# A change to a kernel

A Trainium2 kernel in Tile for eight cores. Each change is traced through the code before it is run; then its result is given, and at the end why.

## The inputs

From the reference program:

~~~python
kernel_name = 'mk_seq_postln_d1_jaxref_r8_26aad3'
_drawn_inputs = setup_float32
def setup_float32(seed: int=0):
    np.random.seed(seed)
    _w = jnp.asarray
    def _L0_attn_setup():
        import jax, jax.numpy as jnp
        import numpy as np
        import math
        NUM_HEADS = 8
        D_HEAD = 128
        DEPTH = 1
        LAMBDA_INIT = 0.8 - 0.6 * math.exp(-0.3 * DEPTH)
        EPS = 1e-05
        key = jax.random.key(0)
        ks = jax.random.split(key, 10)
        B, N, D = (2, 256, 128)
        s = 0.02
        return {'X': jax.random.normal(ks[0], (B, N, D), jnp.float32), 'Wq': jax.random.normal(ks[1], (2 * D_HEAD * NUM_HEADS, D), jnp.float32) * s, 'Wk': jax.random.normal(ks[2], (2 * D_HEAD * NUM_HEADS, D), jnp.float32) * s, 'Wv': jax.random.normal(ks[3], (2 * D_HEAD * NUM_HEADS, D), jnp.float32) * s, 'Wo': jax.random.normal(ks[4], (D, 2 * D_HEAD * NUM_HEADS), jnp.float32) * s, 'lambda_q1': jax.random.normal(ks[5], (NUM_HEADS, D_HEAD), jnp.float32) * 0.1, 'lambda_k1': jax.random.normal(ks[6], (NUM_HEADS, D_HEAD), jnp.float32) * 0.1, 'lambda_q2': jax.random.normal(ks[7], (NUM_HEADS, D_HEAD), jnp.float32) * 0.1, 'lambda_k2': jax.random.normal(ks[8], (NUM_HEADS, D_HEAD), jnp.float32) * 0.1, 'rms_scale': jnp.ones((2 * D_HEAD,), jnp.float32)}
    _L0_attn_in = _L0_attn_setup()
    def _L0_ffn_setup():
        import jax, jax.numpy as jnp
        import numpy as np
        NUM_EXPERTS = 8
        EXPERT_CAPACITY = 2.0
        key = jax.random.key(0)
        k1, k2, k3, k4 = jax.random.split(key, 4)
        B, T, C, H, E = (4, 512, 128, 512, NUM_EXPERTS)
        x = jax.random.normal(k1, (B, T, C), jnp.float32)
        gate_w = jax.random.normal(k2, (C, E), jnp.float32) * 0.02
        w1 = jax.random.normal(k3, (E, C, H), jnp.float32) * 0.02
        w2 = jax.random.normal(k4, (E, H, C), jnp.float32) * 0.02
        return {'x': x, 'gate_w': gate_w, 'w1': w1, 'w2': w2}
    _L0_ffn_in = _L0_ffn_setup()
    _d = {'L0_attn_X': _L0_attn_in['X'], 'L0_attn_Wq': _L0_attn_in['Wq'], 'L0_attn_Wk': _L0_attn_in['Wk'], 'L0_attn_Wv': _L0_attn_in['Wv'], 'L0_attn_Wo': _L0_attn_in['Wo'], 'L0_attn_lambda_q1': _L0_attn_in['lambda_q1'], 'L0_attn_lambda_k1': _L0_attn_in['lambda_k1'], 'L0_attn_lambda_q2': _L0_attn_in['lambda_q2'], 'L0_attn_lambda_k2': _L0_attn_in['lambda_k2'], 'L0_attn_rms_scale': _L0_attn_in['rms_scale'], 'L0_ffn_gate_w': _L0_ffn_in['gate_w'], 'L0_ffn_w1': _L0_ffn_in['w1'], 'L0_ffn_w2': _L0_ffn_in['w2']}
    _x0 = _d['L0_attn_X']
    _d['L0_attn_X'] = jax.random.normal(jax.random.fold_in(jax.random.key(0), 1), (2, 1024, 128), dtype=_x0.dtype)
    del _x0
    return _d
def setup_float32(seed=0):
    import zlib
    import numpy as np
    out = dict(_drawn_inputs(seed))
    spreads = {'L0_attn_rms_scale': (1.0, 0.2)}
    factors = {'L0_attn_lambda_k2': 3.025, 'L0_ffn_gate_w': 5.373, 'L0_ffn_w1': 4.805, 'L0_ffn_w2': 4.739}
    for name, (base, spread) in spreads.items():
        noise = np.random.default_rng([zlib.crc32(name.encode()), seed]).standard_normal(out[name].shape)
        drawn = base * np.exp(spread * noise) if base else spread * noise
        out[name] = jnp.asarray(drawn.astype(out[name].dtype))
    for name, factor in factors.items():
        out[name] = (out[name] * factor).astype(out[name].dtype)
    return out
def setup_inputs():
    return {k: jnp.asarray(v).astype(jnp.bfloat16) for k, v in setup_float32(0).items()}
~~~

## The kernel

This version passes the check below. Parts that the changes do not touch are left out, as marked.

~~~python
import math
import concourse.bass as bass
from concourse import mybir
from concourse.libnrt import PhysicalAddress, get_dma_mask_from_physical, logical_to_physical_core_id
from concourse.masks import make_identity
F32 = mybir.dt.float32
F16 = mybir.dt.float16
BF = mybir.dt.bfloat16
ALU = mybir.AluOpType
ACTF = mybir.ActivationFunctionType
ENG = mybir.EngineType
LAMBDA_INIT = 0.8 - 0.6 * math.exp(-0.3)
SCALE = 1.0 / math.sqrt(128.0)
EPS = 1e-5
GROUP = [list(range(8))]
ROUNDS = 4
CAND = 32
S_MIN = 1.0
S_MAX = 32768.0
def input_shard_spec():
    return {"L0_attn_X": ("core_a", None, None)}
def kernel(tc, ins, outs):
    nc = tc.nc
    with tc.manual_schedule(engines={ENG.PE, ENG.Activation, ENG.DVE, ENG.Pool, ENG.SP}):
        kernel_body(tc, nc, ins, outs)
def kernel_body(tc, nc, ins, outs):
    X = ins["L0_attn_X"]
    out = outs[0]
    with tc.sbuf_pool(name="cst", bufs=1) as cst, tc.sbuf_pool(name="work", bufs=3) as work:
        wqo = cst.tile([128, 2, 128], BF, name="wqo")
        wko = cst.tile([128, 2, 128], BF, name="wko")
        wvo = cst.tile([128, 2, 128], BF, name="wvo")
        woo = cst.tile([128, 128, 2], BF, name="woo")
        wq0 = cst.tile([128, 2, 128], BF, name="wq0")
        wk0 = cst.tile([128, 2, 128], BF, name="wk0")
        xk = cst.tile([128, 8, 128], BF, name="xk")
        w1 = cst.tile([128, 8, 512], BF, name="w1")
        w2 = cst.tile([128, 8, 4, 128], BF, name="w2")
        gw = cst.tile([128, 8], BF, name="gw")
        gs = cst.tile([128, 2], BF, name="gs")
        lam4 = cst.tile([8, 4, 128], BF, name="lam4")
        Wq, Wk, Wv, Wo = (ins["L0_attn_W" + c] for c in "qkvo")
        pairs = "(p j) d -> p j d"
        z = cst.tile([128, 2, 128], F32, name="z")
        warm = cst.tile([128, 512], BF, name="warm")
        idb = cst.tile([128, 128], BF, name="idb")
        nc.sync.dma_start(out=wq0[:], in_=Wq[0:256, :].rearrange(pairs, j=2))
        nc.scalar.dma_start(out=wk0[:], in_=Wk[0:256, :].rearrange(pairs, j=2))
        nc.sync.dma_start(out=xk[:], in_=X[0].rearrange("(p t) d -> p t d", t=8))
        nc.vector.memset(warm[:], 0.0)
        make_identity(nc, idb[:])
        nc.scalar.preload_act_table_set("natural_log_exp_and_others")
        pid_sp = nc.sync.partition_id()
        pid_act = nc.scalar.partition_id()
        hrow = bass.ds(pid_sp * 256, 256)
        hrow_act = bass.ds(pid_act * 256, 256)
        nc.sync.dma_start(out=wqo[:], in_=Wq[hrow, :].rearrange(pairs, j=2))
        nc.sync.dma_start(out=wko[:], in_=Wk[hrow, :].rearrange(pairs, j=2))
        nc.scalar.dma_start(out=woo[:], in_=Wo[:, hrow_act].rearrange("d (p j) -> d p j", j=2))
        nc.scalar.dma_start(out=wvo[:], in_=Wv[hrow_act, :].rearrange(pairs, j=2))
        nc.gpsimd.dma_start(out=gw[:], in_=ins["L0_ffn_gate_w"][:, :])
        nc.gpsimd.dma_start(out=gs[:], in_=ins["L0_attn_rms_scale"].rearrange("(p j) -> p j", j=2))
        for i, n in enumerate(("lambda_q1", "lambda_k1", "lambda_q2", "lambda_k2")):
            nc.sync.dma_start(out=lam4[:, i], in_=ins["L0_attn_" + n][:, :])
        idf = cst.tile([128, 128], F32, name="idf")
        idh = cst.tile([128, 136], F16, name="idh")
        onesf = cst.tile([128, 128], F32, name="onesf")
        onesb = cst.tile([128, 128], BF, name="onesb")
        onesh = cst.tile([128, 128], F16, name="onesh")
        mhalf = cst.tile([128, 2], F32, name="mhalf")
        epst = cst.tile([128, 1], F32, name="epst")
        xk1 = cst.tile([128, 8, 130], BF, name="xk1")
# ... lines 73 to 78 left out
        ci = cst.tile([128, CAND], mybir.dt.int32, name="ci")
        cand = cst.tile([128, ROUNDS, CAND], F32, name="cand")
        step = cst.tile([128, ROUNDS, CAND], F32, name="step")
        nc.vector.tensor_copy(idf[:], idb[:])
        nc.vector.tensor_copy(idh[:, 0:128], idb[:])
        nc.gpsimd.tensor_copy(xk1[:, 0:4, 0:128], xk[:, 0:4])
        nc.gpsimd.tensor_copy(xk1[:, 4:8, 0:128], xk[:, 4:8])
        nc.gpsimd.iota(ci[:], [[1, CAND]], base=1, channel_multiplier=0)
        for r in range(ROUNDS):
            nc.gpsimd.tensor_scalar(cand[:, r], ci[:], float(CAND) ** -(r + 1), None, op0=ALU.mult)
            nc.gpsimd.memset(step[:, r], float(CAND) ** -(r + 1))
        allo = cst.tile([128, 2, 2, 4, 128], BF, name="allo")
        nc.gpsimd.memset(allo[:], 0.0)
        xoT = cst.tile([128, 256], BF, name="xoT")
        xT = cst.tile([128, 8, 128], BF, name="xT")
        M0 = cst.tile([128, 256], F16, name="M0")
        ownM = cst.tile([128, 256], F16, name="ownM")
        ownG = cst.tile([128, 264], F16, name="ownG")
        allM = cst.tile([128, 8, 256], F16, name="allM")
        allG = cst.tile([128, 8, 264], F16, name="allG")
        QT = cst.tile([128, 8, 512], F16, name="QT")
        nlam = cst.tile([128, 8], F32, name="nlam")
        acc = cst.tile([128, 2, 136], F32, name="acc")
        gsf = cst.tile([128, 2], F32, name="gsf")
        gwc = cst.tile([128, 8], F32, name="gwc")
        gwl = cst.tile([128, 8], F16, name="gwl")
        woT = cst.tile([128, 2, 136], F16, name="woT")
        rall = cst.tile([128, 8, 2, 2], F32, name="rall")
        okc = cst.tile([128, 1], F32, name="okc")
        flag = cst.tile([1, 1], mybir.dt.int32, name="flag")
        pid = nc.vector.partition_id()
        pid_pool = nc.gpsimd.partition_id()
        own_x = xk[:].rearrange("p (j c) d -> p j c d", j=2)[:, :, bass.ds(pid % 4, 1)].rearrange("p j o d -> p j (o d)")
        x1 = cst.tile([128, 2, 128], F32, name="x1")
        x1b = cst.tile([128, 2, 128], BF, name="x1b")
        x1T = cst.tile([128, 256], BF, name="x1T")
        p = cst.tile([128, 2, 8], F32, name="p")
        pall = cst.tile([128, 8, 16], F32, name="pall")
        tall = cst.tile([128, 8, 2], F32, name="tall")
        wm = cst.tile([128, 2, 8], F32, name="wm")
        st = cst.tile([128, 2, 6], F32, name="st")
        mv = cst.tile([128, 2, 2], F32, name="mv")
        rstd = cst.tile([128, 2], F32, name="rstd")
        fin = cst.tile([128, 2, 128], BF, name="fin")
        def rstd_of(j):
            nc.scalar.activation(rstd[:, j : j + 1], mv[:, j, 1:2], ACTF.Ln, bias=epst[:])
            nc.scalar.activation(rstd[:, j : j + 1], rstd[:, j : j + 1], ACTF.Exp, scale=-0.5)
        mxn = cst.tile([128, 2], F32, name="mxn")
        gd = cst.tile([128, 2, 8], F32, name="gd")
        se = cst.tile([128, 2], F32, name="se")
        pe = cst.tile([128, 2, 8], F32, name="pe")
        def gate_max():
            nc.vector.tensor_reduce(mxn[:], acc[:, :, 128:136], axis=mybir.AxisListType.X, op=ALU.max)
        def gate_sub():
            nc.vector.tensor_tensor(
                gd[:], acc[:, :, 128:136], mxn[:].unsqueeze(2).to_broadcast([128, 2, 8]), op=ALU.subtract
            )
        def gate_exp(j):
            a = dict(accum_out=se[:, 1:2]) if j == 1 else {}
            nc.scalar.activation(pe[:, j], gd[:, j], ACTF.Exp, scale=rstd[:, j : j + 1], **a)
            if j == 0:
                x1b_of(0)
                nc.vector.tensor_reduce(se[:, 0:1], pe[:, 0], axis=mybir.AxisListType.X, op=ALU.add)
        def x1b_of(j):
            nc.vector.tensor_scalar(
                x1b[:, j], acc[:, j, 0:128], mv[:, j, 0:1], rstd[:, j : j + 1], op0=ALU.subtract, op1=ALU.mult
            )
            nc.tensor.transpose(x1p[j][:], x1b[:, j], idb[:])
        def x1T_of(j):
            nc.vector.tensor_copy(x1T[:, j * 128 : j * 128 + 128], x1p[j][:])
        def gate_p():
            nc.vector.reciprocal(se[:], se[:])
            nc.vector.tensor_tensor(p[:], pe[:], se[:].unsqueeze(2).to_broadcast([128, 2, 8]), op=ALU.mult)
        EARLY = 3
        hps = {}
        py = []
        hts = {}
        def f1_mm(e, j):
            if (e, j) not in hps:
                pool, tag = (py[0], "Y") if py and (e, j) == (EARLY, 0) else (ph, "h")
                hps[e, j] = pool.tile([128, 4, 128], F32, tag=tag, name="h")
            for k in range(4):
                nc.tensor.matmul(
                    hps[e, j][:, k], lhsT=w1[:, e, bass.ds(k, 128, 4)], rhs=x1T[:, j * 128 : j * 128 + 128],
                    start=True, stop=True,
                )
        def f1_gelu(e, j):
            hts[e, j] = work.tile([128, 4, 128], BF, tag="hT", bufs=16, name="hT")
            nc.scalar.activation(hts[e, j][:], hps[e, j][:], ACTF.Gelu)
        def norm(rs, lam, us, js, P):
# ... lines 169 to 171 left out
            for j in js:
                t1[j] = work.tile([128, 128], F32, tag="t1%d" % j, name="t1")
                nc.vector.tensor_scalar(
                    t1[j][:], us[j][:, 1, 0:128], rs[:, j, 1:2], lam, op0=ALU.mult, op1=ALU.mult
                )
            for j in js:
                nc.vector.scalar_tensor_tensor(
                    out=P[:, j], in0=us[j][:, 0, 0:128], scalar=rs[:, j, 0:1], in1=t1[j][:],
                    op0=ALU.mult, op1=ALU.add,
                )
        def safe_attention():
            with tc.sbuf_pool(name="fb", bufs=1) as fb, tc.psum_pool(name="fp", bufs=1) as fp:
                nc.scalar.preload_act_table_set("natural_log_exp_and_others")
                xTf = fb.tile([128, 8, 128], F32, name="xTf")
                xoTf = fb.tile([128, 256], F32, name="xoTf")
                nc.vector.tensor_copy(xTf[:], xT[:])
                nc.vector.tensor_copy(xoTf[:], xoT[:])
                nc.vector.tensor_copy(acc[:, :, 0:128], own_x)
                t = fp.tile([128, 2, 8], F32, tag="a", name="fg")
# ... lines 191 to 195 left out
                with tc.For_i(0, 8, 1) as h:
                    rows = bass.ds(h * 256, 256)
                    wq = fb.tile([128, 2, 128], BF, tag="wq", name="wq")
                    wk = fb.tile([128, 2, 128], BF, tag="wk", name="wk")
                    nc.sync.dma_start(out=wq[:], in_=Wq[rows, :].rearrange("(m p) d -> p m d", m=2))
                    nc.sync.dma_start(out=wk[:], in_=Wk[rows, :].rearrange("(m p) d -> p m d", m=2))
                    us = fb.tile([128, 2, 2, 129], F32, tag="us", name="us")
                    with tc.For_i(0, 2, 1) as m:
                        wqm = fb.tile([128, 128], BF, tag="wqm", name="wqm")
                        wkm = fb.tile([128, 128], BF, tag="wkm", name="wkm")
                        nc.vector.tensor_copy(wqm[:], wq[:, bass.ds(m, 1)].rearrange("p o d -> p (o d)"))
                        nc.vector.tensor_copy(wkm[:], wk[:, bass.ds(m, 1)].rearrange("p o d -> p (o d)"))
                        Mf = fb.tile([128, 128], F32, tag="Mf", name="Mf")
                        Qf = fb.tile([128, 128], F32, tag="Qf", name="Qf")
                        t = fp.tile([128, 128], F32, tag="a", name="fm")
                        nc.tensor.matmul(t[:], lhsT=wqm[:], rhs=wkm[:], start=True, stop=True)
                        nc.vector.tensor_copy(Mf[:], t[:])
                        with tc.For_i(0, 2, 1) as j:
                            xj = fb.tile([128, 128], F32, tag="xj", name="xj")
                            nc.vector.tensor_copy(xj[:], xoTf[:, bass.ds(j * 128, 128)])
                            t = fp.tile([128, 128], F32, tag="a", name="fq")
                            nc.tensor.matmul(t[:], lhsT=Mf[:], rhs=xj[:], start=True, stop=True)
                            nc.vector.tensor_copy(Qf[:], t[:])
                            s = fp.tile([128, 2, 512], F32, tag="s", name="fs")
# ... lines 220 to 224 left out
                            mx = fb.tile([128, 1], F32, tag="mx", name="mx")
                            e = fb.tile([128, 8, 128], F16, tag="e", name="fe")
                            eT = fb.tile([128, 8, 128], F16, tag="eT", name="feT")
                            sv = s[:].rearrange("p k n -> p (k n)")
                            nc.vector.tensor_reduce(mx[:], sv, axis=mybir.AxisListType.X, op=ALU.max)
                            nc.vector.tensor_scalar(mx[:], mx[:], -SCALE, None, op0=ALU.mult)
                            nc.scalar.activation(
                                e[:].rearrange("p t q -> p (t q)"), sv, ACTF.Exp, scale=SCALE, bias=mx[:]
                            )
                            t = fp.tile([128, 8, 128], F16, tag="a", name="fet")
# ... lines 235 to 237 left out
                            u = fp.tile([128, 129], F32, tag="a", name="fu")
                            for k in range(8):
                                nc.tensor.matmul(
                                    u[:], lhsT=eT[:, k], rhs=xk1[:, k, 0:129], start=(k == 0), stop=(k == 7)
                                )
                            nc.vector.tensor_copy(us[:, bass.ds(j, 1), bass.ds(m, 1)].rearrange("p o m f -> p (o m f)"), u[:])
                    P = fb.tile([128, 2, 128], F16, tag="P", name="fP")
                    PT = fb.tile([128, 2, 128], F16, tag="PT", name="fPT")
                    ss = fb.tile([128, 2], F32, tag="ss", name="fss")
                    junk = fb.tile([128, 128], F32, tag="junk", name="fjunk")
                    rs = fb.tile([128, 2, 2], F32, tag="rs", name="frs")
                    lam = fb.tile([128, 1], F32, tag="lam", name="flam")
                    nc.vector.tensor_copy(lam[:], nlam[:, bass.ds(h, 1)])
                    norm(rs, lam[:], [us[:, j] for j in range(2)], (0, 1), P)
                    t = fp.tile([128, 2, 128], F16, tag="a", name="ftp")
# ... lines 253 to 255 left out
                    for j in range(2):
                        gn = fp.tile([128, 264], F32, tag="a", name="fgn")
                        nc.tensor.matmul(
                            gn[:], lhsT=PT[:, j], rhs=allG[:, bass.ds(h, 1)].rearrange("p o f -> p (o f)"),
                            start=True, stop=True,
                        )
                        nc.vector.tensor_tensor_reduce(
                            out=junk[:], in0=gn[:, 0:128], in1=P[:, j], scale=1.0 / 256, scalar=EPS,
                            op0=ALU.mult, op1=ALU.add, accum_out=ss[:, j : j + 1],
                        )
                        nc.scalar.activation(ss[:, j : j + 1], ss[:, j : j + 1], ACTF.Ln)
                        nc.scalar.activation(ss[:, j : j + 1], ss[:, j : j + 1], ACTF.Exp, scale=-0.5)
                        nc.vector.scalar_tensor_tensor(
                            out=acc[:, j], in0=gn[:, 128:264], scalar=ss[:, j : j + 1], in1=acc[:, j],
                            op0=ALU.mult, op1=ALU.add,
                        )
                for j in range(2):
# ... lines 273 to 285 left out
                nc.scalar.preload_act_table_set("gelu_and_others")
        with tc.psum_pool(name="pS", bufs=3) as pS, tc.psum_pool(name="pU", bufs=3) as pU, tc.psum_pool(
            name="pM", bufs=1
        ) as pM:
            def misc(shape, dt, tag="mA", name="misc"):
                return pM.tile(shape, dt, tag=tag, name=name)
            def heat(n, cols=256):
                t = pU.tile([128, 512], F32, tag="U", name="heat") if cols == 256 else misc([128, 512], F32, "mB")
                for _ in range(n):
                    nc.tensor.matmul(t[:, 0:cols], lhsT=warm[:, 0:128], rhs=warm[:, 0:cols], start=True, stop=True)
            def maps(dst, wq, wk):
                ts = [misc([128, 128], F32, tag=tag, name="pmap") for tag in ("mA", "mB")]
                for j in range(2):
                    for m in range(2):
                        nc.tensor.matmul(
                            ts[m][:], lhsT=wq[m * 64 : m * 64 + 64, j], rhs=wk[m * 64 : m * 64 + 64, j],
                            start=(j == 0), stop=(j == 1),
                        )
                nc.scalar.copy(dst[:, 0:128], ts[0][:])
                nc.vector.tensor_copy(dst[:, 128:256], ts[1][:])
            def own_maps():
                maps(ownM, wqo, wko)
            def own_gate():
                nc.vector.tensor_copy(gsf[:], gs[:])
                t = misc([128, 8], F32, tag="mB", name="pgm")
                nc.tensor.matmul(t[:], lhsT=onesb[:], rhs=gw[:], start=True, stop=True)
                nc.vector.scalar_tensor_tensor(
                    out=gwc[:], in0=t[:], scalar=-1.0 / 128, in1=gw[:], op0=ALU.mult, op1=ALU.add
                )
                nc.vector.tensor_copy(idh[:, 128:136], gwc[:])
            def own_wo():
                t = misc([128, 2, 136], F32, tag="mA", name="pwo")
                for j in range(2):
                    nc.tensor.matmul(t[:, j], lhsT=woo[:, :, j], rhs=idh[:], start=True, stop=True)
                for j in range(2):
                    nc.vector.tensor_scalar(
                        woT[:, j], t[:, j], gsf[:, j : j + 1], 1.0 - LAMBDA_INIT, op0=ALU.mult, op1=ALU.mult
                    )
            def own_gn():
                t = misc([128, 264], F32, tag="mB", name="pgn")
                for j in range(2):
                    nc.tensor.matmul(t[:, 0:128], lhsT=wvo[:, j], rhs=wvo[:, j], start=(j == 0), stop=(j == 1))
                for j in range(2):
                    nc.tensor.matmul(t[:, 128:264], lhsT=wvo[:, j], rhs=woT[:, j], start=(j == 0), stop=(j == 1))
                nc.vector.tensor_copy(ownG[:], t[:])
            pid_pe = nc.tensor.partition_id()
            heat(5)
            maps(M0, wq0, wk0)
            heat(2)
            own_gate()
            tq = pS.tile([128, 2, 128], BF, tag="S", name="pxo")
            for j in range(2):
                nc.tensor.transpose(
                    tq[:, j], xk[:, bass.ds(pid_pe % 4 + 4 * j, 1), :].rearrange("p o d -> p (o d)"), idb[:]
                )
            nc.vector.tensor_copy(xoT[:], tq[:].rearrange("p j q -> p (j q)"))
            def emit_q(h, src):
                if h == 0:
                    for m, eng in ((0, nc.scalar.copy), (1, nc.vector.tensor_copy)):
                        t = misc([128, 256], F32, tag="mA" if m == 0 else "mB", name="pq0")
                        nc.tensor.matmul(
                            t[:], lhsT=src[:, m * 128 : m * 128 + 128], rhs=xoT[:], start=True, stop=True
                        )
                        eng(QT[:, h, m * 256 : m * 256 + 256], t[:])
                    return
                t = pS.tile([128, 512], F32, tag="S", name="pq")
                for m in range(2):
                    nc.tensor.matmul(
                        t[:, m * 256 : m * 256 + 256], lhsT=src[:, m * 128 : m * 128 + 128], rhs=xoT[:],
                        start=True, stop=True,
                    )
                nc.vector.tensor_copy(QT[:, h], t[:])
            tk = [pS.tile([128, 4, 128], BF, tag="S", name="pxk") for _ in range(2)]
            for k in range(4):
                nc.tensor.transpose(tk[0][:, k], xk[:, k], idb[:])
            nc.scalar.copy(xT[:, 0:2], tk[0][:, 0:2])
            emit_q(0, M0)
            nc.scalar.copy(xT[:, 2:4], tk[0][:, 2:4])
            own_maps()
            for k in range(4):
                nc.tensor.transpose(tk[1][:, k], xk[:, 4 + k], idb[:])
            nc.vector.tensor_copy(xT[:, 4:8], tk[1][:])
            ls = cst.tile([8, 2], F32, name="ls")
            le = cst.tile([8, 2], F32, name="le")
            def lam_a():
                pr = work.tile([8, 128], F32, name="pr")
                for i in range(2):
                    nc.vector.tensor_tensor_reduce(
                        out=pr[:], in0=lam4[:, 2 * i], in1=lam4[:, 2 * i + 1], scale=1.0, scalar=0.0,
                        op0=ALU.mult, op1=ALU.add, accum_out=ls[:, i : i + 1],
                    )
                nc.scalar.activation(le[:], ls[:], ACTF.Exp)
                nc.vector.tensor_tensor(gwl[:], gwc[:], idh[:, 128:136], op=ALU.subtract)
            def lam_b():
                nl8 = cst.tile([8, 1], F32, name="nl8")
                nc.vector.scalar_tensor_tensor(
                    out=nl8[:], in0=le[:, 1:2], scalar=-LAMBDA_INIT, in1=le[:, 0:1], op0=ALU.add, op1=ALU.subtract
                )
                dl = cst.tile([8, 8], F32, name="dl")
                nc.vector.tensor_scalar(dl[:], idf[0:8, 0:8], nl8[:], None, op0=ALU.mult)
                t = misc([128, 3, 8], F32, name="plam")
                nc.tensor.matmul(t[:, 0], lhsT=onesf[0:8, :], rhs=dl[:], start=True, stop=True)
                for j in range(2):
                    for k, g in enumerate((idh[:, 128:136], gwl[:])):
                        nc.tensor.matmul(
                            t[:, 1 + j], lhsT=xoT[:, j * 128 : j * 128 + 128], rhs=g, start=(k == 0), stop=(k == 1),
                        )
                nc.vector.tensor_copy(nlam[:], t[:, 0])
                nc.vector.tensor_copy(acc[:, :, 128:136], t[:, 1:3])
                nc.vector.tensor_copy(acc[:, :, 0:128], own_x)
            U = {}
            E = {}
            PP = {}
            def qk(i):
                h, kt = divmod(i, 8)
                s = pS.tile([128, 512], F32, tag="S", name="S")
                if h < 7:
                    nc.tensor.matmul(s[:], lhsT=xT[:, kt], rhs=QT[:, h], start=True, stop=True)
                else:
                    j, u = divmod(kt, 4)
                    qv = QT[:, h].rearrange("p (m j q) -> p m j q", m=2, j=2)[:, :, j]
                    for k in range(2):
                        nc.tensor.matmul(
                            s[:, k * 256 : k * 256 + 256].rearrange("p (m q) -> p m q", m=2),
                            lhsT=xT[:, 2 * u + k], rhs=qv, start=True, stop=True,
                        )
                e = work.tile([128, 4, 128], F16, tag="E", bufs=8, name="E")
                nc.scalar.activation(e[:].rearrange("p a q -> p (a q)"), s[:], ACTF.Exp, scale=SCALE)
                E[i] = e
            def pv(i):
                h, kt = divmod(i, 8)
                if kt == 0:
                    U[h] = [pU.tile([128, 2, 129], F32, tag="U", name="U") for _ in range(2)]
                e = E.pop(i)
                if h < 7:
                    todo = [(j, m, kt, m * 2 + j) for j in range(2) for m in range(2)]
                else:
                    j, u = divmod(kt, 4)
                    todo = [(j, m, 2 * u + k, k * 2 + m) for k in range(2) for m in range(2)]
                for j, m, k, a in todo:
                    nc.tensor.matmul(
                        U[h][j][:, m], lhsT=e[:, a], rhs=xk1[:, k, 0:129],
                        start=(k == 0 and m == 0), stop=(k == 7 and m == 1), skip_group_check=True,
                    )
            def us_copy(h):
                us = work.tile([128, 2, 2, 129], F32, tag="us", name="us")
                for j in range(2):
                    nc.vector.tensor_copy(us[:, j], U[h][j][:])
                PP[h] = [us]
            def post_norm(h):
                P = work.tile([128, 2, 128], F16, tag="P", name="P")
                norm(rall[:, h], nlam[:, h : h + 1], [PP[h][0][:, j] if h < 6 else U[h][j][:] for j in range(2)], (0, 1), P)
                PP[h] = [P]
            def post_t(h):
                P = PP[h][0]
                tp = misc([128, 2, 128], F16, tag="mA", name="tp")
                for j in range(2):
                    nc.tensor.transpose(tp[:, j], P[:, j], idh[:, 0:128])
                PT = work.tile([128, 2, 128], F16, tag="PT", name="PT")
                nc.scalar.copy(PT[:], tp[:])
                PP[h].append(PT)
            def post_gn(h):
                P, PT = PP[h]
                ss = work.tile([128, 2], F32, tag="ss", name="ss")
                gns = []
                for j in range(2):
                    gn = misc([128, 264], F32, tag="mA" if j == 0 else "mB", name="gn")
                    nc.tensor.matmul(gn[:], lhsT=PT[:, j], rhs=allG[:, h], start=True, stop=True)
                    gns.append(gn)
                for j in range(2):
                    junk = work.tile([128, 128], F32, tag="junk", name="junk")
                    nc.vector.tensor_tensor_reduce(
                        out=junk[:], in0=gns[j][:, 0:128], in1=P[:, j], scale=1.0 / 256, scalar=EPS,
                        op0=ALU.mult, op1=ALU.add, accum_out=ss[:, j : j + 1],
                    )
                r = work.tile([128, 2], F32, tag="r", name="r")
                nc.gpsimd.tensor_tensor(r[:], ss[:], mhalf[:], op=ALU.pow)
                PP[h] = [gns, r]
            def post_acc(h):
                gns, r = PP[h]
                for j in range(2):
                    nc.vector.scalar_tensor_tensor(
                        out=acc[:, j], in0=gns[j][:, 128:264], scalar=r[:, j : j + 1], in1=acc[:, j],
                        op0=ALU.mult, op1=ALU.add,
                    )
            P7 = work.tile([128, 2, 128], F16, tag="P", name="P")
            PT7 = work.tile([128, 2, 128], F16, tag="PT", name="PT")
            ss7 = work.tile([128, 2], F32, tag="ss", name="ss")
            r7 = work.tile([128, 2], F32, tag="r", name="r")
            gn7 = {}
            def last_norm(j):
                norm(rall[:, 7], nlam[:, 7:8], [U[7][k][:] for k in range(2)], (j,), P7)
            def last_t(j):
                tp = pS.tile([128, 128], F16, tag="S", name="tp7")
                nc.tensor.transpose(tp[:], P7[:, j], idh[:, 0:128])
                nc.scalar.copy(PT7[:, j], tp[:])
            def last_gn(j):
                gn = gn7[j] = pS.tile([128, 264], F32, tag="S", name="gn7")
                nc.tensor.matmul(gn[:], lhsT=PT7[:, j], rhs=allG[:, 7], start=True, stop=True)
            def last_ss(j):
                junk = work.tile([128, 128], F32, tag="junk", name="junk")
                nc.vector.tensor_tensor_reduce(
                    out=junk[:], in0=gn7[j][:, 0:128], in1=P7[:, j], scale=1.0 / 256, scalar=EPS,
                    op0=ALU.mult, op1=ALU.add, accum_out=ss7[:, j : j + 1],
                )
            def last_r(j):
                nc.scalar.activation(r7[:, j : j + 1], ss7[:, j : j + 1], ACTF.Ln)
                nc.scalar.activation(r7[:, j : j + 1], r7[:, j : j + 1], ACTF.Exp, scale=-0.5)
            def last_acc(j):
                nc.vector.scalar_tensor_tensor(
                    out=acc[:, j], in0=gn7[j][:, 128:264], scalar=r7[:, j : j + 1], in1=acc[:, j],
                    op0=ALU.mult, op1=ALU.add,
                )
            NT = 64
            LAG = 3
            for i in range(NT):
                h, kt = divmod(i, 8)
                qk(i)
                if i == 0:
                    own_wo()
                if i == 2:
                    own_gn()
                    with tc.collective(replica_groups=GROUP, shared_outs=[allM[:], allG[:]], sems=2) as cc:
                        rm, rg = cc.sems
                        cc.remote_dma_broadcast_einops(allM[:], ownM[:], remote_sem=rm, repeat="R p f -> S p R f")
                        cc.remote_dma_broadcast_einops(allG[:], ownG[:], remote_sem=rg, repeat="R p f -> S p R f")
                        cc.wait_inc(rm, 16, acquire=[allM[:]])
                        cc.wait_inc(rg, 16, acquire=[allG[:]])
                if i == 7:
                    lam_a()
                if i == 9:
                    lam_b()
                if i >= LAG:
                    pv(i - LAG)
                if 1 <= h < 7:
# ... lines 521 to 548 left out
                if i == 12:
                    nc.vector.memset(w1[0:1, 0, 0:1], 0.0)
                    nc.vector.memset(w2[0:1, 0, 0, 0:1], 0.0)
                    nc.sync.dma_start(out=w1[:], in_=ins["L0_ffn_w1"].rearrange("e c h -> c e h"))
                    nc.sync.dma_start(out=w2[:], in_=ins["L0_ffn_w2"].rearrange("e (p k) c -> p e k c", k=4))
            post_gn(6)
            pv(NT - 3)
# ... lines 556 to 558 left out
            last_gn(0)
            heat(5)
            last_norm(1)
            last_t(1)
            last_ss(0)
            last_r(0)
            heat(2)
            last_gn(1)
            post_acc(6)
            okr = work.tile([128, 32], F32, name="okr")
            rv = rall[:].rearrange("p h j m -> p (h j m)")
            nc.vector.tensor_scalar(okr[:], rv, 1.0 / S_MAX, None, op0=ALU.is_ge)
            nc.vector.scalar_tensor_tensor(
                out=okr[:], in0=rv, scalar=1.0 / S_MIN, in1=okr[:], op0=ALU.is_le, op1=ALU.mult, accum_out=okc[:]
            )
            okp = misc([1, 1], F32, tag="mA", name="okp")
            nc.tensor.matmul(okp[:], lhsT=okc[:], rhs=onesf[:, 0:1], start=True, stop=True)
            last_ss(1)
            last_r(1)
            last_acc(0)
            nc.vector.tensor_scalar(flag[:], okp[:], 128 * 32 - 0.5, None, op0=ALU.is_lt)
            nc.vector.bn_stats(st[:, 0], acc[:, 0, 0:128])
            heat(9, 512)
            last_acc(1)
            unsafe = nc.values_load(flag[0:1, 0:1], min_val=0, max_val=1)
        with tc.psum_pool(name="ph", bufs=3, reuse_waits="tile") as ph:
            with tc.psum_pool(name="pX", bufs=1) as pX:
                x1p = [pX.tile([128, 128], BF, name="x1p%d" % j) for j in range(2)]
# ... lines 587 to 612 left out
                name="py", bufs=3, reuse_waits="tile"
            ) as pool_y:
                py.append(pool_y)
                Y = {}
                TILES = (
# ... lines 618 to 620 left out
                def f2(e, j):
                    if (e, j) not in Y:
                        es, tag = next((x, tag) for x, tag in TILES[j].items() if e in x)
                        pool = pool_y if tag == "Y" else ph
                        t = pool.tile([128, len(es), 128], F32, tag=tag, name="Y")
                        for k, x in enumerate(es):
                            Y[x, j] = t[:, k]
                    y = Y[e, j]
                    for k in range(4):
                        nc.tensor.matmul(y, lhsT=hts[e, j][:, k], rhs=w2[:, e, k], start=(k == 0), stop=(k == 3))
                resid = {}
                base = {}
                kks = {}
                cmps = {}
                later = {}
                def probs(b, i):
                    return pall[:].rearrange("p r (j e) -> p (r j) e", j=2)[:, 8 * b : 8 * b + 8, bass.ds(i, 1)]
                def search_cmp(r, b):
                    cmp = cmps[b] = work.tile([128, 8, CAND], F16, tag="cmp%d" % b, name="cmp")
                    cd = cand[:, r].unsqueeze(1).to_broadcast([128, 8, CAND])
                    if r < 2:
                        v = probs(b, pid).to_broadcast([128, 8, CAND])
                    else:
                        v = resid[b][:].unsqueeze(2).to_broadcast([128, 8, CAND])
                    if r == 0:
                        nc.vector.tensor_tensor(cmp[:], v, cd, op=ALU.is_ge)
                        return
                    k = kks[b]
                    o = 1 - b
                    if o in later:
                        ro, ko = later.pop(o)
                        new = work.tile([128, 8], F32, tag="resid%d" % o, name="resid")
                        old = probs(o, pid).rearrange("p k o -> p (k o)") if ro == 1 else resid[o][:]
                        nc.vector.tensor_scalar(new[:], old, ko[:], None, op0=ALU.subtract)
                        resid[o] = new
                    nc.vector.scalar_tensor_tensor(
                        out=cmp[:], in0=v, scalar=k[:], in1=cd, op0=ALU.subtract, op1=ALU.is_ge
                    )
                    if r + 1 < ROUNDS:
                        later[b] = (r, k)
                    if r == 1:
                        base[b] = k
                    else:
                        ks = work.tile([128, 1], F32, tag="ks%d" % b, name="ks")
                        nc.gpsimd.tensor_tensor(ks[:], k[:], base[b][:], op=ALU.add)
                        base[b] = ks
                def search_cnt(r, b):
                    cmp = cmps[b]
                    cnt = pg.tile([128, CAND], F32, tag="g%d" % b, name="cnt")[:]
                    for k in range(8):
                        nc.tensor.matmul(cnt, lhsT=onesh[:], rhs=cmp[:, k], start=(k == 0), stop=(k == 7))
                    kk = kks[b] = work.tile([128, 1], F32, tag="kk%d" % b, bufs=ROUNDS, name="kk")
                    cj = work.tile([128, CAND], F32, tag="cj", name="cj")
                    nc.vector.scalar_tensor_tensor(
                        out=cj[:], in0=cnt, scalar=255.5, in1=step[:, r], op0=ALU.is_ge, op1=ALU.mult, accum_out=kk[:]
                    )
                    if r + 1 == ROUNDS:
                        nc.vector.tensor_tensor(thr2[:, b : b + 1], kk[:], base[b][:], op=ALU.add)
                thr2 = cst.tile([128, 2], F32, name="thr2")
                def thresholds():
                    with tc.collective(replica_groups=GROUP, shared_outs=[tall[:]], sems=1) as cc:
                        (recv,) = cc.sems
                        cc.remote_dma_broadcast_einops(tall[:], thr2[:], remote_sem=recv, repeat="R p f -> S p R f")
                        cc.wait_inc(recv, 16, acquire=[tall[:]])
                def weights():
                    tv = tall[:, :, bass.ds(pid // 4, 1)].rearrange("p e o -> p o e").to_broadcast([128, 2, 8])
                    nc.vector.tensor_tensor(wm[:], p[:], tv, op=ALU.is_ge)
                    nc.vector.tensor_tensor(wm[:], wm[:], p[:], op=ALU.mult)
                WEIGHED = (0, 1, 2, 3, 4)
                YS = {}
                zp = pg.tile([128, 128], F32, tag="g0", name="zp")
                zb = cst.tile([128, 1, 128], F32, name="zb")
                st2 = work.tile([128, 2, 6], F32, tag="st", name="st2")
                mv2 = work.tile([128, 2, 2], F32, tag="mv", name="mv2")
                rstd2 = work.tile([128, 2], F32, name="rstd2")
                def add(e, j):
                    w = wm[:, j, e : e + 1]
                    if (e, j) == (1, 0):
                        nc.vector.tensor_scalar(zb[:, j], Y[e, j], w, None, op0=ALU.mult)
                        return
                    zc = zb if j == 0 and e % 2 else z
                    nc.vector.scalar_tensor_tensor(
                        out=zc[:, j], in0=Y[e, j], scalar=w, in1=(x1 if e == (0, 5)[j] else zc)[:, j],
                        op0=ALU.mult, op1=ALU.add,
                    )
                def merge(j, t):
                    nc.vector.tensor_tensor(z[:, j], z[:, j], t, op=ALU.add)
                def weigh(e):
                    YS[e] = work.tile([128, 128], BF, tag="YS", bufs=5, name="YS")
                    nc.scalar.activation(YS[e][:], Y[e, 1], ACTF.Copy, scale=wm[:, 1, e : e + 1])
                def add_weighed():
                    for e in WEIGHED:
                        nc.tensor.matmul(
                            zp[:], lhsT=idb[:], rhs=YS[e][:], start=(e == WEIGHED[0]), stop=(e == WEIGHED[-1])
                        )
                def ln_stats(j):
                    nc.vector.bn_stats(st2[:, j], z[:, j])
                def ln_aggr(j):
                    nc.vector.bn_aggr(mv2[:, j], st2[:, j])
                def ln_rstd(j):
                    nc.scalar.activation(
                        rstd2[:, j : j + 1], mv2[:, j, 1:2], ACTF.Abs_reciprocal_sqrt, bias=epst[:]
                    )
                def ln_out(j):
                    nc.vector.tensor_scalar(
                        fin[:, j], z[:, j], mv2[:, j, 0:1], rstd2[:, j : j + 1], op0=ALU.subtract, op1=ALU.mult
                    )
                for j in range(2):
# ... lines 729 to 781 left out
        with tc.collective(replica_groups=GROUP, shared_outs=[allo[:]], sems=len(parts)) as cc:
            for arm in tc.SwitchCoreId([ENG.Pool]):
# ... lines 784 to 796 left out
                if rank == 0:
                    for (j, part), sem in zip(parts, cc.sems):
                        cc.wait_inc(sem, sum(bin(m).count("1") for m in masks), acquire=[allo[part, :, j]])
        rows = out.rearrange("b (p j c) d -> p b j (c d)", j=2, c=4)
        for i, (j, part) in enumerate(parts):
# ... lines 802 to 804 left out
~~~

## The check

Each version is built for the chip and then run in the instruction-level simulator with its race detector on. The run must end, and the outputs must be finite and agree with the reference within bounds. A version can fail by a data race, a semaphore race, a deadlock, NaN or inf, wrong values, a read of memory that it has not written, or a refusal by the build. The simulator fills memory that was never written with NaN and refuses most reads of bytes that still belong to an earlier tile. Tile gives a tile its slot at its first write; tiles of one tag take their slots in the order in which the code first writes them, while other ready work may be reordered; a deadlock over slots is found when the kernel is built.

## Change 1, to the kernel above

~~~diff
--- before.py
+++ after.py
@@ -44,22 +44,20 @@
         z = cst.tile([128, 2, 128], F32, name="z")
         warm = cst.tile([128, 512], BF, name="warm")
         idb = cst.tile([128, 128], BF, name="idb")
-        nc.sync.dma_start(out=wq0[:], in_=Wq[0:256, :].rearrange(pairs, j=2))
+        nc.scalar.dma_start(out=xk[:], in_=X[0].rearrange("(p t) d -> p t d", t=8))
+        pid_sp = nc.sync.partition_id()
+        hrow = bass.ds(pid_sp * 256, 256)
+        nc.scalar.dma_start(out=wq0[:], in_=Wq[0:256, :].rearrange(pairs, j=2))
         nc.scalar.dma_start(out=wk0[:], in_=Wk[0:256, :].rearrange(pairs, j=2))
-        nc.sync.dma_start(out=xk[:], in_=X[0].rearrange("(p t) d -> p t d", t=8))
         nc.vector.memset(warm[:], 0.0)
         make_identity(nc, idb[:])
         nc.scalar.preload_act_table_set("natural_log_exp_and_others")
-        pid_sp = nc.sync.partition_id()
-        pid_act = nc.scalar.partition_id()
-        hrow = bass.ds(pid_sp * 256, 256)
-        hrow_act = bass.ds(pid_act * 256, 256)
         nc.sync.dma_start(out=wqo[:], in_=Wq[hrow, :].rearrange(pairs, j=2))
         nc.sync.dma_start(out=wko[:], in_=Wk[hrow, :].rearrange(pairs, j=2))
-        nc.scalar.dma_start(out=woo[:], in_=Wo[:, hrow_act].rearrange("d (p j) -> d p j", j=2))
-        nc.scalar.dma_start(out=wvo[:], in_=Wv[hrow_act, :].rearrange(pairs, j=2))
-        nc.gpsimd.dma_start(out=gw[:], in_=ins["L0_ffn_gate_w"][:, :])
-        nc.gpsimd.dma_start(out=gs[:], in_=ins["L0_attn_rms_scale"].rearrange("(p j) -> p j", j=2))
+        nc.sync.dma_start(out=gw[:], in_=ins["L0_ffn_gate_w"][:, :])
+        nc.sync.dma_start(out=gs[:], in_=ins["L0_attn_rms_scale"].rearrange("(p j) -> p j", j=2))
+        nc.sync.dma_start(out=woo[:], in_=Wo[:, hrow].rearrange("d (p j) -> d p j", j=2))
+        nc.sync.dma_start(out=wvo[:], in_=Wv[hrow, :].rearrange(pairs, j=2))
         for i, n in enumerate(("lambda_q1", "lambda_k1", "lambda_q2", "lambda_k2")):
             nc.sync.dma_start(out=lam4[:, i], in_=ins["L0_attn_" + n][:, :])
         idf = cst.tile([128, 128], F32, name="idf")
@@ -83,12 +81,7 @@
         nc.vector.tensor_copy(idh[:, 0:128], idb[:])
         nc.gpsimd.tensor_copy(xk1[:, 0:4, 0:128], xk[:, 0:4])
         nc.gpsimd.tensor_copy(xk1[:, 4:8, 0:128], xk[:, 4:8])
-        nc.gpsimd.iota(ci[:], [[1, CAND]], base=1, channel_multiplier=0)
-        for r in range(ROUNDS):
-            nc.gpsimd.tensor_scalar(cand[:, r], ci[:], float(CAND) ** -(r + 1), None, op0=ALU.mult)
-            nc.gpsimd.memset(step[:, r], float(CAND) ** -(r + 1))
         allo = cst.tile([128, 2, 2, 4, 128], BF, name="allo")
-        nc.gpsimd.memset(allo[:], 0.0)
         xoT = cst.tile([128, 256], BF, name="xoT")
         xT = cst.tile([128, 8, 128], BF, name="xT")
         M0 = cst.tile([128, 256], F16, name="M0")
@@ -294,15 +287,15 @@
                 for _ in range(n):
                     nc.tensor.matmul(t[:, 0:cols], lhsT=warm[:, 0:128], rhs=warm[:, 0:cols], start=True, stop=True)
             def maps(dst, wq, wk):
-                ts = [misc([128, 128], F32, tag=tag, name="pmap") for tag in ("mA", "mB")]
-                for j in range(2):
-                    for m in range(2):
+                t = pU.tile([128, 2, 128], F32, tag="U", name="pmap")
+                for m in range(2):
+                    for j in range(2):
                         nc.tensor.matmul(
-                            ts[m][:], lhsT=wq[m * 64 : m * 64 + 64, j], rhs=wk[m * 64 : m * 64 + 64, j],
+                            t[:, m], lhsT=wq[m * 64 : m * 64 + 64, j], rhs=wk[m * 64 : m * 64 + 64, j],
                             start=(j == 0), stop=(j == 1),
                         )
-                nc.scalar.copy(dst[:, 0:128], ts[0][:])
-                nc.vector.tensor_copy(dst[:, 128:256], ts[1][:])
+                nc.scalar.copy(dst[:, 0:128], t[:, 0])
+                nc.vector.tensor_copy(dst[:, 128:256], t[:, 1])
             def own_maps():
                 maps(ownM, wqo, wko)
             def own_gate():
@@ -329,16 +322,21 @@
                     nc.tensor.matmul(t[:, 128:264], lhsT=wvo[:, j], rhs=woT[:, j], start=(j == 0), stop=(j == 1))
                 nc.vector.tensor_copy(ownG[:], t[:])
             pid_pe = nc.tensor.partition_id()
-            heat(5)
-            maps(M0, wq0, wk0)
-            heat(2)
-            own_gate()
+            heat(7)
             tq = pS.tile([128, 2, 128], BF, tag="S", name="pxo")
             for j in range(2):
                 nc.tensor.transpose(
                     tq[:, j], xk[:, bass.ds(pid_pe % 4 + 4 * j, 1), :].rearrange("p o d -> p (o d)"), idb[:]
                 )
             nc.vector.tensor_copy(xoT[:], tq[:].rearrange("p j q -> p (j q)"))
+            tk = [pS.tile([128, 4, 128], BF, tag="S", name="pxk") for _ in range(2)]
+            def keys(k0):
+                for k in (k0, k0 + 1):
+                    nc.tensor.transpose(tk[k0 // 4][:, k % 4], xk[:, k], idb[:])
+            keys(0)
+            nc.scalar.copy(xT[:, 0:2], tk[0][:, 0:2])
+            maps(M0, wq0, wk0)
+            own_maps()
             def emit_q(h, src):
                 if h == 0:
                     for m, eng in ((0, nc.scalar.copy), (1, nc.vector.tensor_copy)):
@@ -355,15 +353,11 @@
                         start=True, stop=True,
                     )
                 nc.vector.tensor_copy(QT[:, h], t[:])
-            tk = [pS.tile([128, 4, 128], BF, tag="S", name="pxk") for _ in range(2)]
-            for k in range(4):
-                nc.tensor.transpose(tk[0][:, k], xk[:, k], idb[:])
-            nc.scalar.copy(xT[:, 0:2], tk[0][:, 0:2])
             emit_q(0, M0)
+            keys(2)
             nc.scalar.copy(xT[:, 2:4], tk[0][:, 2:4])
-            own_maps()
-            for k in range(4):
-                nc.tensor.transpose(tk[1][:, k], xk[:, 4 + k], idb[:])
+            keys(4)
+            keys(6)
             nc.vector.tensor_copy(xT[:, 4:8], tk[1][:])
             ls = cst.tile([8, 2], F32, name="ls")
             le = cst.tile([8, 2], F32, name="le")
@@ -383,6 +377,8 @@
                 )
                 dl = cst.tile([8, 8], F32, name="dl")
                 nc.vector.tensor_scalar(dl[:], idf[0:8, 0:8], nl8[:], None, op0=ALU.mult)
+                return dl
+            def lam_c(dl):
                 t = misc([128, 3, 8], F32, name="plam")
                 nc.tensor.matmul(t[:, 0], lhsT=onesf[0:8, :], rhs=dl[:], start=True, stop=True)
                 for j in range(2):
@@ -501,9 +497,11 @@
             for i in range(NT):
                 h, kt = divmod(i, 8)
                 qk(i)
-                if i == 0:
+                if i == 1:
+                    own_gate()
+                if i == 2:
                     own_wo()
-                if i == 2:
+                if i == 4:
                     own_gn()
                     with tc.collective(replica_groups=GROUP, shared_outs=[allM[:], allG[:]], sems=2) as cc:
                         rm, rg = cc.sems
@@ -511,10 +509,17 @@
                         cc.remote_dma_broadcast_einops(allG[:], ownG[:], remote_sem=rg, repeat="R p f -> S p R f")
                         cc.wait_inc(rm, 16, acquire=[allM[:]])
                         cc.wait_inc(rg, 16, acquire=[allG[:]])
+                    nc.gpsimd.iota(ci[:], [[1, CAND]], base=1, channel_multiplier=0)
+                    for r in range(ROUNDS):
+                        nc.gpsimd.tensor_scalar(cand[:, r], ci[:], float(CAND) ** -(r + 1), None, op0=ALU.mult)
+                        nc.gpsimd.memset(step[:, r], float(CAND) ** -(r + 1))
+                    nc.gpsimd.memset(allo[:], 0.0)
                 if i == 7:
                     lam_a()
                 if i == 9:
-                    lam_b()
+                    dl = lam_b()
+                if i == 11:
+                    lam_c(dl)
                 if i >= LAG:
                     pv(i - LAG)
                 if 1 <= h < 7:
~~~

### Trace

1. The diff, hunk by hunk.
   - Loads: `xk`, `wq0`, `wk0` now all issue on the Activation queue. `wqo`, `wko`, `gw`, `gs`, `woo`, `wvo` issue on SP, with `hrow` from `pid_sp`. `pid_act` and `hrow_act` are gone.
   - Pool: `iota`, the `cand`/`step` fills and `memset(allo)` leave the prologue.
   - `maps`: one `[128, 2, 128]` F32 tile in `pU` tag "U" replaces two `misc` tiles in "mA" and "mB"; loop order becomes m outer, j inner.
   - Prologue: `heat(7)`, then `tq`, `tk`, `keys(0)`, `maps` twice, `emit_q`, `keys(2)`, `keys(4)`, `keys(6)`. `own_gate()` leaves it.
   - `lam_b` is split; `dl` is returned to `lam_c(dl)`.
   - Loop: `own_gate` at i=1, `own_wo` at i=2, `own_gn` and the collective at i=4, then the Pool fills; `lam_b` at 9, `lam_c` at 11.

2. Loads. `Wo[:, hrow]` on `nc.sync` uses a register value from `nc.sync.partition_id()`, so the value and the issuing engine agree. The same holds for `Wv[hrow, :]`. Does any remaining line use `pid_act` or `hrow_act`? Both uses shown are rewritten. `pid_sp` is now created before its first use. No load casts: all tiles are BF and the inputs are bfloat16, so leaving the gpsimd queue for HWDGE is legal; the Trainium skill's DMA page ties cast and accumulate to GpSimd, and these plain loads do neither. `gs` as `"(p j) -> p j"` with j=2 gives 128 by 2, contiguous in the last dim. `woo` is `[128,128,2]` from `Wo[:, 256 cols]`, unchanged in shape. Tile's dependency tracking covers each reader whichever queue loads.

3. `maps` in PSUM. Tile size is 2*128*4 = 1024 bytes, within a 2 KiB bank. Is interleaving of groups a hazard? Two groups share one bank, with start flags (m,j): (0,0) start, (0,1) stop, (1,0) start, (1,1) stop. The second start comes after the first group is finished, and clears bits, not data; columns 0:128 keep their data. With the old order j outer, the second start would have cleared the first group's bits midway; the change swapped the loops, which is exactly what the shared bank needs.

4. Row tiles in `maps`. `lhsT=wq[m*64 : m*64+64, j]` puts m=0 in rows 0-63 and m=1 in rows 64-127. The PSUM page says two TensorE writes from different row tiles into one bank and quadrant must not be in flight together: row-tiled matmuls may run concurrently, raise `PSUM_COLLISION`, or give silently wrong sums, and same-engine queue order is not enough. Before, m=0 wrote the "mA" tile and m=1 the "mB" tile. The tile page says two live tiles never share a bank, so the two row tiles had different banks. Now both write `t`, a single bank, on all four quadrants (output is 128 partitions). Sequence on PE: (m0,j0), (m0,j1), (m1,j0), (m1,j1). Between the second and third there is no semaphore: both read already loaded SBUF and both write the same tile on the same engine, where Tile gives queue order only. So matmul 2 on rows 0-63 and matmul 3 on rows 64-127 can overlap on one bank and quadrants 0-3. The old code used two tiles for precisely this pattern.

5. Does anything separate them? For `maps(M0, wq0, wk0)`, all four operands come from `wq0` and `wk0`, whole-tile loads, waited for by matmul 1. The LDWEIGHTS for matmul 3 targets other row groups, which the TensorE page says can be pulled ahead and its MATMUL overlap with a start delta near 4 ns. For `own_maps()` the same four run again with `wqo`, `wko`. The copies on ACT and DVE come after. Nothing printed stands between the rows.

6. The copies. `nc.scalar.copy(dst[:, 0:128], t[:, 0])` and `nc.vector.tensor_copy(dst[:, 128:256], t[:, 1])` read the same bank from two engines, which would collide if concurrent. Tile serialises any same-bank pair of two engines within a tensor, so this second hazard closes by the bank-level dependency.

7. Slots in "S", bufs=3. First writes: `tq` by the transposes, `tk[0]` at `keys(0)`, `tk[1]` at `keys(4)`. `emit_q(0, M0)` uses `misc` for h=0, not "S". The first `qk(0)` tile takes `tq`'s slot after the `xoT` copy; `qk(1)` takes `tk[0]`'s after the copies to `xT[:, 0:4]`; `qk(2)` takes `tk[1]`'s after the copy to `xT[:, 4:8]`. `keys(2)` writes `tk[0]` after the copy of its first half, into columns 2 and 3; each transpose is complete in itself. No cycle.

8. Slots in "U", bufs=3. `heat(7)`, `M0` map, `ownM` map, then `U[0]` two tiles at i=3. `U[0][0]` reuses heat's slot (nothing reads heat) and `U[0][1]` the M0 map's, released after both copies. No cycle.

9. "mA" and "mB". `emit_q(0)` uses both. At i=1 `own_gate` takes "mB", i=2 `own_wo` "mA", i=4 `own_gn` "mB", i=11 `lam_c` "mA". Each is read close after its write. `emit_q` for later heads and posts sit in left-out lines 521 to 548; `post_t(0)` needs `allG`, and h≥1 starts at i=8.

10. Names and first reads. `own_gate` at i=1 writes `gwc`, `gsf` and `idh[:, 128:136]`; `own_wo` at i=2 reads `idh[:]` and `gsf`; `lam_a` at i=7 reads `gwc` and `idh`; `own_gn` at i=4 reads `woT`. `lam_c` at 11 writes `nlam` and `acc`, read by `post_norm` and `post_acc` in left-out lines of that same range: whether any post for head 0 comes before i=11 is not printed. Head 0's last `pv` is issue i=10 (LAG 3, item 7), so its norm follows `pv(7)` at i=10 at the earliest, and the h≥1 block is where it would sit. That place is left open.

11. Pool. `cand`, `step` and `allo` are written at i=4, behind the collective's waits on Pool or another queue, and read in the search and final collective, long after. The remote writes to `allo` by peers come after two further collectives, `thresholds()` among them, and rank 0 joins those later than its memset in program order. `ci` to `tensor_scalar` on Pool is a tracked dependency with each partition on its own core.

12. Weighing. One fault stands: step 4's two row tiles writing one bank with only queue order, certain in every schedule since PE order is fixed and nothing waits between. It is a PSUM bank conflict, met at the first `maps(M0, wq0, wk0)`, ahead of the open place in step 10. The race detector would be expected to report it. The forecast is a failure by a data race.

Verdict before the run: it fails with a data race (chance of passing: 20 in 100).

### Result

The version failed with a data race.

~~~text
concourse.bass_interp.WorkerRaceCondition: Worker process crashed during simulation: 1 (exit code 1), 2 (exit code 1), 3 (exit code 1), 4 (exit code 1), 5 (exit code 1), 6 (exit code 1), 7 (exit code 1), 8 (exit code 1)
Worker 1 raised bass_rust.PsumBankConflict: PSUM bank conflict (core 0): PE WRITE(pmap_224) and the earlier PE WRITE(pmap_224) both use PSUM bank 5, partitions 0-31, and nothing orders them: the earlier instruction is PE instruction #26 and engine PE is only synchronized with PE instructions through #0. PSUM collision: two Tensor Engine matmuls from different row tiles (stationary operands at SBUF partitions 0 and 64, tiling mode 64x128) write the same PSUM bank quadrant (partitions 0-127 and 0-127) without ordering. The PE array runs different row tiles of one tiling mode concurrently; on trn [cut]
Prior Instruction I-226 :  PE Matmult out=[dt.float32@pmap_224_set:[[256, 128], [1, 128]]] in=[dt.bfloat16@wk0_107_set+128:[[256, 64], [1, 128]], dt.bfloat16@wq0_106_set+128:[[256, 64], [1, 128]]] start_tensor_calc=False stop_tensor_calc=True tile_size=(64, 128) tile_position=(0, 0) ldweights=False  layer=timed_kernel
Current Instruction I-227 :  PE Matmult out=[dt.float32@pmap_224_set+128:[[256, 128], [1, 128]]] in=[dt.bfloat16@wk0_107_set+16384:[[256, 64], [1, 128]], dt.bfloat16@wq0_106_set+16384:[[256, 64], [1, 128]]] start_tensor_calc=True stop_tensor_calc=False tile_size=(64, 128) tile_position=(64, 0) ldweights=False  layer=timed_kernel
Prior Instruction Traceback:
File "kernel.py", line 25, in kernel
kernel_body(tc, nc, ins, outs)
File "kernel.py", line 338, in kernel_body
maps(M0, wq0, wk0)
File "kernel.py", line 293, in maps
nc.tensor.matmul(
~~~

## Trying a fix

Step 4 found this fault: prior I-226 is `m`=0, `j`=1 at `tile_position=(0, 0)`, current I-227 `m`=1, `j`=0 at (64, 0), both writing `pmap_224` in bank 5. The message is cut after "on trn". The repair must give each `m` its own bank.

~~~diff
--- before.py
+++ after.py
@@ -288,13 +288,13 @@
                     nc.tensor.matmul(t[:, 0:cols], lhsT=warm[:, 0:128], rhs=warm[:, 0:cols], start=True, stop=True)
             def maps(dst, wq, wk):
-                t = pU.tile([128, 2, 128], F32, tag="U", name="pmap")
+                ts = [pU.tile([128, 128], F32, tag="U", name="pmap"), misc([128, 128], F32, tag="mB", name="pmap")]
                 for m in range(2):
                     for j in range(2):
                         nc.tensor.matmul(
-                            t[:, m], lhsT=wq[m * 64 : m * 64 + 64, j], rhs=wk[m * 64 : m * 64 + 64, j],
+                            ts[m][:], lhsT=wq[m * 64 : m * 64 + 64, j], rhs=wk[m * 64 : m * 64 + 64, j],
                             start=(j == 0), stop=(j == 1),
                         )
-                nc.scalar.copy(dst[:, 0:128], t[:, 0])
-                nc.vector.tensor_copy(dst[:, 128:256], t[:, 1])
+                nc.scalar.copy(dst[:, 0:128], ts[0][:])
+                nc.vector.tensor_copy(dst[:, 128:256], ts[1][:])
             def own_maps():
                 maps(ownM, wqo, wko)
~~~

Rows 0-63 write a "U" bank and rows 64-127 the "mB" bank, so no two row tiles meet. The pools still take 3 + 3 + 2 = 8 banks, and the "U" order of heat, `M0`, `ownM`, `U[0]` is unchanged. "mB" passes from `M0` to `ownM` to `emit_q(0)`, each after a DVE copy, without a cycle. The left-out loop lines may still use `allM`, `nlam` or `acc` before their later writes; that is the main risk. Chance of passing: 78 in 100.

The patched version passed the check.

The pass confirms that giving each `m` its own bank removes the reported conflict; the patched version was not run on a chip. It cures the fault, and `maps` keeps one of its two tiles in `pU`. It gives up an overlap: the m=1 matmuls for `ownM` wait until DVE has copied M0's half out of "mB". The main risk named in the forecast was a guess at left-out lines. The printed lines show no second place to mend. The try says that the repair must give each `m` its own bank; an ordering that keeps the two row tiles' writes from being in flight together would also have met the rule.

## Why change 1 failed

The deciding rule is in the message and in the Trainium skill's PSUM page: two TensorE writes from different row tiles may not be in flight together on one bank and quadrant. Before the change, the "mA" and "mB" tiles protected these lines, since live tiles never share a bank. The fault is real on the chip too: that page reports error 1004 at four or more fp32 columns per matmul, and each of these writes 128.

The trace in hindsight. Step 4 decided it, and step 5 rightly found nothing to separate the pair.

Step 11 is loose: "behind the collective's waits on Pool or another queue". By default `cc.wait_inc` executes nothing and holds no engine, so neither of the two `wait_inc` calls holds the fills. The step also counts two further collectives before the peers' writes to `allo`; the printed lines show one, in `thresholds()`. The failing result does not bear on either.

The failing run stopped at the first `maps`, so beyond what the build checks, slots among it, it settled none of the later steps. The patched version leaves `allo`, `lam_c` and the Pool fills alone, so its pass supports them in the simulator. Step 10 left open whether a post for head 0 precedes i=11, resting on left-out lines; that pass suggests that the place is harmless. Step 9 also leaned on those lines, and it says falsely that `post_t(0)` needs `allG`: `post_t` reads `P` and `idh`, and it is `post_gn` that reads `allG`.

To carry over. When a change merges PSUM tiles written by matmuls whose stationary operands start at different row groups, check that row tiles which write the same quadrants still have separate banks, or that something beyond queue order keeps their writes apart; regrouping start and stop flags does not order them.
